# A change to a kernel

A Trainium2 kernel in Tile for eight cores. Each change is traced through the code before it is run; then its result is given, and at the end why.

## The kernel

This version passes the check below. Lines that stand in the diff are not repeated here, as marked.

~~~python
import numpy as np
import concourse.bass as bass
import concourse.tile as tile
from concourse import mybir
F32 = mybir.dt.float32
F16 = mybir.dt.float16
BF16 = mybir.dt.bfloat16
I32 = mybir.dt.int32
# ... lines 9 to 14 stand in the diff
def kernel(tc, ins, outs):
    nc = tc.nc
    x, txt = ins["x"], ins["txt"]
    out = outs[0]
    p = np.arange(16)[None, :]
# ... lines 20 to 98 stand in the diff
        h_sb = cp.tile([128, 9, 64], F32, name="h_sb")
        h1 = cp.tile([128, 9, 64], F32, name="h1")
        obs = {
            0: cp.tile([128, 5, 64], BF16, name="ob0"),
            2: cp.tile([128, 2, 64], BF16, name="ob2"),
# ... lines 104 to 120 stand in the diff
                    nc.vector.tensor_copy(dst, src)
                else:
                    nc.scalar.copy(dst, src)
# ... lines 124 to 179 stand in the diff
            nc.tensor.matmul(qk_t[:, 32:64], lhsT=wk2, rhs=tcols, start=True, stop=True)
            for h in range(4):
                r = slice(32 * h, 32 * h + 32)
# ... lines 183 to 281 stand in the diff
            nc.vector.reciprocal(rc[0:P, 0:4 * n], ov[:, :, 16])
            on = wk.tile([128, 4, 64], F16, name=f"on{c}", tag="on")
# ... lines 284 to 303 stand in the diff
            z = wk.tile([128, 4, 8], F32, name=f"z{c}", tag="z")
# ... lines 305 to 310 stand in the diff
            nc.vector.tensor_scalar(dn[0:P, 0:n], th[0:P, 0:n], -1.0, 1.0, op0=ALU.mult, op1=ALU.add)
            nc.vector.reciprocal(dn[0:P, 0:n], dn[0:P, 0:n])
            nc.vector.scalar_tensor_tensor(th[0:P, 0:n], th[0:P, 0:n], 1.0, dn[0:P, 0:n], op0=ALU.add, op1=ALU.mult)
            sm = wk.tile([128, 4], F32, name=f"sm{c}", tag="sm")
            nc.vector.tensor_reduce(sm[0:P, 0:n], th[0:P, 0:n], axis=AX.X, op=ALU.add)
            nc.vector.reciprocal(sm[0:P, 0:n], sm[0:P, 0:n])
            nc.vector.tensor_tensor(th[0:P, 0:n], th[0:P, 0:n], mk[0:P, 0:n], op=ALU.mult)
# ... lines 318 to 360 stand in the diff
            F = 320 if c == 0 else 64 * n
            every = cp.tile([128, 8, F], BF16, name=f"every{c}")
            with tc.collective(replica_groups=[list(range(8))], shared_outs=[every[:]], sems=1) as cc:
                (recv,) = cc.sems
                inc = cc.remote_dma_broadcast_einops(every[:], obs[c][:].rearrange("p t d -> p (t d)"), remote_sem=recv, repeat="R p f -> S p R f")
                cc.wait_inc(recv, inc, acquire=[every[:]])
            for q in range(n // 2):
                for a in range(2):
# ... lines 369 to 409 stand in the diff
~~~

## The check

Each version is built for the chip and then run in the instruction-level simulator with its race detector on. The run must end, and the outputs must be finite and agree with the reference within bounds. A version can fail by a data race, a semaphore race, a deadlock, NaN or inf, wrong values, a read of memory that it has not written, or a refusal by the build. The simulator fills memory that was never written with NaN and refuses most reads of bytes that still belong to an earlier tile. Tile gives a tile its slot at its first write; tiles of one tag take their slots in the order in which the code first writes them, while other ready work may be reordered; a deadlock over slots is found when the kernel is built.

## Change 1, to the kernel above

~~~diff
--- before.py
+++ after.py
@@ -9,6 +9,8 @@
 ALU = mybir.AluOpType
 ACTF = mybir.ActivationFunctionType
 AX = mybir.AxisListType
+ENG = mybir.EngineType
+SAFE = (74.0 / 64.0) ** 2
 def input_shard_spec():
     m = ("core_a", "core_b", "hbm")
     return {"x": (m, None, None, None), "txt": (m, None, None)}
@@ -20,79 +22,93 @@
     f = np.arange(9)[:, None]
     ang = 2 * np.pi * f * p / 16
     dft_np = np.concatenate([np.cos(ang) / 4, -np.sin(ang) / 4], 0).astype(np.float16)
-    const_np = np.zeros((128, 272), np.float16)
-    const_np[0:64, 144:208] = const_np[0:64, 208:272] = np.eye(64) - 1.0 / 64
+    const_np = np.zeros((128, 324), np.float16)
     const_np[:, 0:128] = np.eye(128)
-    const_np[0:18, 128:144] = dft_np
+    const_np[0:64, 128:192] = const_np[0:64, 192:256] = np.eye(64) - 1.0 / 64
+    const_np[0:64, 256:320] = np.kron(np.eye(4), np.ones((16, 16)))
+    const_np[0:64, 320:324] = np.kron(np.eye(4), np.ones((16, 1)))
+    c_dft = nc.inline_tensor(dft_np, name="c_dft")
     c_const = nc.inline_tensor(const_np, name="c_const")
     with (
         tc.sbuf_pool(name="const", bufs=1) as cp,
         tc.sbuf_pool(name="work", bufs=2) as wk,
-        tc.sbuf_pool(name="pp", bufs=5) as ppool,
+        tc.sbuf_pool(name="pp", bufs=4) as ppool,
         tc.psum_pool(name="ps", bufs=2) as ps,
         tc.psum_pool(name="pm", bufs=3) as pm,
         tc.psum_pool(name="po", bufs=1) as po,
+        tc.manual_schedule(engines={ENG.PE, ENG.Activation, ENG.DVE, ENG.SP}),
     ):
+        eps = cp.tile([128, 1], F32, name="eps")
+        nc.vector.memset(eps[:], 1e-5)
+        warm = cp.tile([128, 1], F32, name="warm")
+        nc.scalar.activation(warm[:], eps[:], ACTF.Sqrt)
+        dft = cp.tile([18, 16], F16, name="dft")
+        nc.sync.dma_start(out=dft[:], in_=c_dft[:, :])
         wf = cp.tile([18, 64, 64], BF16, name="wf")
         nc.sync.dma_start(out=wf[:], in_=ins["L0_tok_W"][:, :].rearrange("d (r c) -> r d c", r=18))
-        cst = cp.tile([128, 272], F16, name="cst")
-        nc.scalar.dma_start(out=cst[:], in_=c_const[:, :])
+        cst = cp.tile([128, 324], F16, name="cst")
+        nc.gpsimd.dma_start(out=cst[:], in_=c_const[:, :])
         ident = cst[:, 0:128]
-        dft = cst[0:18, 128:144]
-        cen = cst[0:64, 144:272]
+        cen = cst[0:64, 128:256]
+        hmask = cst[0:64, 256:320]
+        hsel = cst[0:64, 320:324]
+        wqkv = cp.tile([64, 3, 64], BF16, name="wqkv")
+        nc.gpsimd.dma_start(out=wqkv[:], in_=ins["L0_attn_w_qkv"][:, :].rearrange("(s r) c -> r s c", s=3))
+        tx = cp.tile([32, 64], BF16, name="tx")
+        nc.gpsimd.dma_start(out=tx[:], in_=txt[0])
         xs = cp.tile([128, 17, 4, 64], BF16, name="xs")
         xv = x[0].rearrange("c (n h j) v -> h c n (j v)", n=16, h=2, j=4)
         xsf = xs[:].rearrange("p n j v -> p n (j v)")
         for lo, hi in ((0, 5), (5, 9), (9, 16)):
             for h in range(2):
-                eng = nc.sync if h == 0 else nc.scalar
-                eng.dma_start(out=xsf[64 * h:64 * h + 64, lo:hi], in_=xv[h][:, lo:hi])
-        wqkv = cp.tile([64, 3, 64], BF16, name="wqkv")
-        nc.gpsimd.dma_start(out=wqkv[:], in_=ins["L0_attn_w_qkv"][:, :].rearrange("(s r) c -> r s c", s=3))
-        tx = cp.tile([32, 64], BF16, name="tx")
-        nc.gpsimd.dma_start(out=tx[:], in_=txt[0])
+                nc.sync.dma_start(out=xsf[64 * h:64 * h + 64, lo:hi], in_=xv[h][:, lo:hi])
+        w1r = cp.tile([64, 1024], BF16, name="w1r")
+        b1r = cp.tile([1, 1024], BF16, name="b1r")
+        nc.sync.dma_start(out=w1r[:].rearrange("k (e m) -> k e m", e=8), in_=ins["L0_ffn_W1"][:, :, :].rearrange("e k m -> k e m"))
+        nc.sync.dma_start(out=b1r[:].rearrange("k (e m) -> k e m", e=8), in_=ins["L0_ffn_b1"][:, :].unsqueeze(0))
         wpn = cp.tile([64, 64], BF16, name="wpn")
         nc.sync.dma_start(out=wpn[:], in_=ins["L0_attn_w_proj"][:, :])
         wpa = cp.tile([65, 64], BF16, name="wpa")
         nc.sync.dma_start(out=wpa[64:65, :], in_=ins["L0_attn_b_proj"][:].unsqueeze(0))
-        w1r = cp.tile([64, 1032], BF16, name="w1r")
-        b1r = cp.tile([1, 1032], BF16, name="b1r")
-        nc.gpsimd.dma_start(out=w1r[:, 0:1024].rearrange("k (e m) -> k e m", e=8), in_=ins["L0_ffn_W1"][:, :, :].rearrange("e k m -> k e m"))
-        nc.sync.dma_start(out=w1r[:, 1024:1032], in_=ins["L0_ffn_gate_w"][:, :])
-        nc.sync.dma_start(out=b1r[:, 0:1024].rearrange("k (e m) -> k e m", e=8), in_=ins["L0_ffn_b1"][:, :].unsqueeze(0))
-        nc.sync.dma_start(out=b1r[:, 1024:1032], in_=ins["L0_ffn_gate_b"][:].unsqueeze(0))
+        gwa = cp.tile([65, 8], BF16, name="gwa")
+        nc.sync.dma_start(out=gwa[0:64, :], in_=ins["L0_ffn_gate_w"][:, :])
+        nc.sync.dma_start(out=gwa[64:65, :], in_=ins["L0_ffn_gate_b"][:].unsqueeze(0))
         w2 = cp.tile([128, 8, 64], BF16, name="w2")
         nc.sync.dma_start(out=w2[:], in_=ins["L0_ffn_W2"][:, :, :].rearrange("e k m -> k e m"))
         b2 = cp.tile([8, 64], BF16, name="b2")
         nc.sync.dma_start(out=b2[:], in_=ins["L0_ffn_b2"][:, :])
-        eps = cp.tile([128, 1], F32, name="eps")
-        nc.vector.memset(eps[:], 1e-5)
-        warm = cp.tile([128, 1], F32, name="warm")
-        nc.scalar.activation(warm[:], eps[:], ACTF.Sqrt)
-        on64 = cp.tile([1, 128], BF16, name="on64")
-        nc.gpsimd.memset(on64[:], 1.0 / 64)
         wqT = cp.tile([64, 4, 32], BF16, name="wqT")
         wkT = cp.tile([64, 4, 32], BF16, name="wkT")
-        wvT = cp.tile([64, 64], BF16, name="wvT")
         nc.vector.memset(wqT[:], 0.0)
         nc.vector.memset(wkT[:], 0.0)
-        va = cp.tile([128, 8, 4, 17], F16, name="va")
-        nc.gpsimd.memset(va[:, :, :, 16:17], 1.0)
         vbd = cp.tile([128, 4, 17], F16, name="vbd")
         nc.vector.memset(vbd[:], 0.0)
         kbd = cp.tile([128, 4, 32], BF16, name="kbd")
         nc.vector.memset(kbd[:], 0.0)
         qbd = cp.tile([128, 4, 32], BF16, name="qbd")
         nc.vector.memset(qbd[:], 0.0)
+        nmx = cp.tile([128, 1056], BF16, name="nmx")
+        nc.vector.memset(nmx[:], 0.0)
+        kone = cp.tile([128, 1], F32, name="kone")
+        nc.vector.memset(kone[:], 0.0)
+        for h in range(4):
+            nc.vector.memset(kone[32 * h:32 * h + 1, :], 1.0)
+        on64 = cp.tile([1, 128], BF16, name="on64")
+        nc.gpsimd.memset(on64[:], 1.0 / 64)
+        va = cp.tile([128, 8, 4, 17], F16, name="va")
+        nc.gpsimd.memset(va[:, :, :, 16:17], 1.0)
         for h in range(4):
             nc.gpsimd.memset(vbd[32 * h:32 * h + 32, h, 16:17], 1.0)
-        identb = cp.tile([128, 128], BF16, name="identb")
-        nc.vector.tensor_copy(identb[:], ident)
+        wvT = cp.tile([64, 64], BF16, name="wvT")
+        for h in range(2):
+            nc.gpsimd.tensor_copy(xs[64 * h:64 * h + 64, 16], xs[64:128, 15, 3:4, :].to_broadcast([64, 4, 64]))
         oT = cp.tile([65, 1056], F16, name="oT")
         nc.gpsimd.memset(oT[64:65, :], 1.0)
+        x2g = cp.tile([65, 1056], F16, name="x2g")
+        nc.gpsimd.memset(x2g[64:65, :], 1.0)
+        identb = cp.tile([128, 128], BF16, name="identb")
         x2T = cp.tile([128, 1056], F16, name="x2T")
         w1c = cp.tile([128, 8, 128], F16, name="w1c")
-        gwc = cp.tile([64, 8], F16, name="gwc")
         hnT = cp.tile([64, 1056], F16, name="hnT")
         q_sb = cp.tile([128, 1024], BF16, name="q_sb")
         k_sb = cp.tile([128, 1024], BF16, name="k_sb")
@@ -104,17 +120,58 @@
             3: cp.tile([128, 2, 64], BF16, name="ob3"),
         }
         nc.gpsimd.memset(obs[0][:, 4, :], 0.0)
-        def misc(shape, dt, name, pool=None):
-            pool = pool or pm
-            return pool.tile(shape, dt, tag="s" if pool is ps else "m", name=name)
+        def misc(shape, dt, name):
+            return pm.tile(shape, dt, tag="m", name=name)
+        def stats(src, n, tag):
+            P = src.shape[0]
+            st = wk.tile([128, 4, 6], F32, name="st" + tag, tag="st")
+            mv = wk.tile([128, 4, 2], F32, name="mv" + tag, tag="mv", bufs=4)
+            for i in range(n):
+                nc.vector.bn_stats(st[:P, i, :], src[:, i, :])
+            for i in range(n):
+                nc.vector.bn_aggr(mv[:P, i, :], st[:P, i, :])
+            return mv
+        def rstd_act(mv, P, n, tag):
+            v = wk.tile([128, 4], F32, name="v" + tag, tag="v")
+            y = wk.tile([128, 4], F32, name="y" + tag, tag="y", bufs=4)
+            nc.scalar.activation(v[:P, :n], mv[:P, :n, 1], ACTF.Sqrt, bias=eps[:P])
+            nc.vector.reciprocal(y[:P, :n], v[:P, :n])
+            return y
+        def rstd_dve(mv, P, n, tag):
+            v = wk.tile([128, 4], F32, name="v" + tag, tag="v")
+            y = wk.tile([128, 4], F32, name="y" + tag, tag="y", bufs=4)
+            t = wk.tile([128, 4], F32, name="t" + tag, tag="t")
+            ti = wk.tile([128, 4], I32, name="ti" + tag, tag="ti")
+            nc.vector.tensor_scalar(v[:P, :n], mv[:P, :n, 1], 1e-5, None, op0=ALU.add)
+            nc.vector.tensor_scalar(ti[:P, :n], v[:P, :n].bitcast(I32), 1, None, op0=ALU.logical_shift_right)
+            nc.vector.tensor_scalar(y[:P, :n].bitcast(I32), ti[:P, :n], -1.0, float(0x5F3759DF), op0=ALU.mult, op1=ALU.add)
+            for _ in range(2):
+                nc.vector.tensor_tensor(t[:P, :n], y[:P, :n], y[:P, :n], op=ALU.mult)
+                nc.vector.scalar_tensor_tensor(t[:P, :n], t[:P, :n], -0.5, v[:P, :n], op0=ALU.mult, op1=ALU.mult)
+                nc.vector.scalar_tensor_tensor(y[:P, :n], t[:P, :n], 1.5, y[:P, :n], op0=ALU.add, op1=ALU.mult)
+            return y
+        def apply(src, dst, mv, y, i0, n):
+            P = src.shape[0]
+            for i in range(n):
+                d, sr = dst[:, i], src[:, i, :]
+                if len(d.shape) == 3:
+                    sr = sr.unsqueeze(1).to_broadcast([P, 2, 64])
+                nc.vector.tensor_scalar(d, sr, mv[:P, i0 + i, 0:1], y[:P, i0 + i:i0 + i + 1], op0=ALU.subtract, op1=ALU.mult)
+        def transposes(src, n, tag):
+            P = src.shape[0]
+            tp = misc([64, 512], F16, "tp" + tag)
+            for i in range(n):
+                nc.tensor.transpose(tp[:, i * P:(i + 1) * P], src[:, i, :], ident[0:P, 0:P])
+            return tp
         M = cp.tile([128, 2, 4, 64], F16, name="M")
         mp = misc([128, 32, 16], F32, "mp")
         for dd in range(32):
-            nc.tensor.matmul(mp[:, dd, :], lhsT=wf[:, 2 * dd:2 * dd + 2, :].rearrange("r a c -> r (a c)"), rhs=dft, start=True, stop=True)
+            nc.tensor.matmul(mp[:, dd, :], lhsT=wf[:, 2 * dd:2 * dd + 2, :].rearrange("r a c -> r (a c)"), rhs=dft[:], start=True, stop=True)
         mpv = mp[:].rearrange("p d (b h j) -> p h d b j", b=2, h=2, j=4)
-        Mv = M[:].rearrange("p b j (d t) -> p t d b j", t=2)
-        for d2 in range(2):
-            for h in range(2):
+        Mv = M[:].rearrange("p b j (d t) -> p t h d b j" if False else "p b j (d t) -> p t d b j", t=2)
+        nc.vector.tensor_copy(identb[:], ident)
+        for h in range(2):
+            for d2 in range(2):
                 src = mpv[64 * d2:64 * d2 + 64, h]
                 dst = Mv[64 * h:64 * h + 64, d2]
                 if d2 == 0:
@@ -124,56 +181,124 @@
         wt = misc([64, 4, 64], BF16, "wt")
         for s in range(3):
             nc.tensor.transpose(wt[:, s, :], wqkv[:, s, :], identb[0:64, 0:64])
-        nc.tensor.transpose(wt[:, 3, :], wpn[:], identb[0:64, 0:64])
         nc.vector.tensor_scalar(wqT[:, :, 1:17], wt[:, 0, :].rearrange("p (h d) -> p h d", h=4), 0.25, None, op0=ALU.mult)
         nc.vector.tensor_copy(wkT[:, :, 1:17], wt[:, 1, :].rearrange("p (h d) -> p h d", h=4))
-        nc.vector.tensor_copy(wvT[:], wt[:, 2, :])
-        nc.vector.tensor_copy(wpa[0:64, :], wt[:, 3, :])
-        def layernorm(src, dst, n, tag, act):
-            P = src.shape[0]
-            st = wk.tile([128, 4, 6], F32, name="st" + tag, tag="st")
-            mv = wk.tile([128, 4, 2], F32, name="mv" + tag, tag="mv")
-            for i in range(n):
-                nc.vector.bn_stats(st[:P, i, :], src[:, i, :])
-            for i in range(n):
-                nc.vector.bn_aggr(mv[:P, i, :], st[:P, i, :])
-            v = wk.tile([128, 4], F32, name="v" + tag, tag="v")
-            y = wk.tile([128, 4], F32, name="y" + tag, tag="y")
-            if act:
-                nc.scalar.activation(v[:P, :n], mv[:P, :n, 1], ACTF.Sqrt, bias=eps[:P])
-                nc.vector.reciprocal(y[:P, :n], v[:P, :n])
-                if tag == "f1":
-                    nc.scalar.activation(warm[:], v[:, 0:1], ACTF.Exp)
-            else:
-                t = wk.tile([128, 4], F32, name="t" + tag, tag="t")
-                ti = wk.tile([128, 4], I32, name="ti" + tag, tag="ti")
-                nc.vector.tensor_scalar(v[:P, :n], mv[:P, :n, 1], 1e-5, None, op0=ALU.add)
-                nc.vector.tensor_scalar(ti[:P, :n], v[:P, :n].bitcast(I32), 1, None, op0=ALU.logical_shift_right)
-                nc.vector.tensor_scalar(y[:P, :n].bitcast(I32), ti[:P, :n], -1.0, float(0x5F3759DF), op0=ALU.mult, op1=ALU.add)
-                for _ in range(2):
-                    nc.vector.tensor_tensor(t[:P, :n], y[:P, :n], y[:P, :n], op=ALU.mult)
-                    nc.vector.scalar_tensor_tensor(t[:P, :n], t[:P, :n], -0.5, v[:P, :n], op0=ALU.mult, op1=ALU.mult)
-                    nc.vector.scalar_tensor_tensor(y[:P, :n], t[:P, :n], 1.5, y[:P, :n], op0=ALU.add, op1=ALU.mult)
-            for i in range(n):
-                d, sr = dst[:, i], src[:, i, :]
-                if len(d.shape) == 3:
-                    sr = sr.unsqueeze(1).to_broadcast([P, 2, 64])
-                nc.vector.tensor_scalar(d, sr, mv[:P, i, 0:1], y[:P, i:i + 1], op0=ALU.subtract, op1=ALU.mult)
-        def transpose_to(dstT, c0, src, n, tag, pool=None):
-            P = src.shape[0]
-            tp = misc([64, 512], F16, "tp" + tag, pool)
-            for i in range(n):
-                nc.tensor.transpose(tp[:, i * P:(i + 1) * P], src[:, i, :], ident[0:P, 0:P])
-            nc.vector.tensor_copy(dstT[0:64, c0:c0 + n * P], tp[:, 0:n * P])
         wq2 = wqT[:].rearrange("p h d -> p (h d)")
         wk2 = wkT[:].rearrange("p h d -> p (h d)")
+        gr = misc([64, 2, 64], F32, "gr")
+        for i, w in enumerate((wqT, wkT)):
+            wd = cp.tile([64, 64], BF16, name=f"wd{i}")
+            nc.gpsimd.tensor_copy(wd[:].rearrange("p (h d) -> p h d", h=4), w[:, :, 1:17])
+            nc.tensor.matmul(gr[:, i, :], lhsT=wd[:], rhs=wd[:], start=True, stop=True)
+        nc.vector.tensor_copy(wvT[:], wt[:, 2, :])
+        nc.vector.tensor_copy(h_sb[0:32, 8, :], tx[:])
+        mvt = stats(h_sb[0:32, 8:9, :], 1, "t")
+        yt = rstd_act(mvt, 32, 1, "t")
+        hnt = wk.tile([32, 1, 64], F16, name="hnt", tag="hnt")
+        def tokens(c, hp, i0):
+            for t in range(2):
+                for a in range(2):
+                    k = 0
+                    for b in range(2):
+                        for j in range(4):
+                            nc.tensor.matmul(hp[64 * a:64 * a + 64, i0 + t, :], lhsT=xs[:, 4 * c + 2 * a + t + b, j, :], rhs=M[:, b, j, :], start=(k == 0), stop=(k == 7))
+                            k += 1
+        hp01 = misc([128, 4, 64], F32, "hp01")
+        tokens(0, hp01, 0)
+        tokens(1, hp01, 2)
+        gk = cp.tile([64, 64], F32, name="gk")
+        nc.vector.tensor_tensor(gk[:], gr[:, 1, :], hmask, op=ALU.mult)
+        nc.vector.tensor_tensor(gk[:], gr[:, 0, :], gk[:], op=ALU.mult)
+        rs = cp.tile([64, 1], F32, name="rs")
+        nc.vector.tensor_reduce(rs[:], gk[:], axis=AX.X, op=ALU.add)
+        hself = cp.tile([64, 4], F32, name="hself")
+        nc.gpsimd.tensor_copy(hself[:], hsel)
+        apply(h_sb[0:32, 8:9, :], hnt[:], mvt, yt, 0, 1)
+        fs = misc([1, 4], F32, "fs")
+        nc.tensor.matmul(fs[:], lhsT=rs[:], rhs=hself[:], start=True, stop=True)
+        fm = cp.tile([1, 1], F32, name="fm")
+        nc.vector.tensor_reduce(fm[:], fs[:], axis=AX.X, op=ALU.max)
+        flag = cp.tile([1, 1], I32, name="flag")
+        nc.vector.tensor_scalar(flag[:], fm[:], SAFE, None, op0=ALU.is_gt)
+        unsafe = nc.values_load(flag[0:1, 0:1], engines=(ENG.PE, ENG.DVE), min_val=0, max_val=1)
+        mv01 = stats(hp01[:], 4, "f01")
+        nc.scalar.copy(h_sb[:, 0:4, :], hp01[:])
+        y01 = rstd_act(mv01, 128, 4, "f01")
+        nc.scalar.activation(warm[:], eps[:], ACTF.Exp)
+        hn01 = wk.tile([128, 4, 64], F16, name="hn01", tag="hn")
+        apply(hp01[:], hn01[:], mv01, y01, 0, 4)
+        we = ps.tile([128, 2, 512], F32, tag="s", name="we")
+        for j in range(2):
+            nc.tensor.matmul(we[:, j, :], lhsT=cen, rhs=w1r[:, 512 * j:512 * j + 512], start=True, stop=False)
+            nc.tensor.matmul(we[:, j, :], lhsT=on64[:], rhs=b1r[:, 512 * j:512 * j + 512], start=False, stop=True)
+        nc.scalar.copy(w1c[:].rearrange("p e m -> p (e m)"), we[:].rearrange("p j m -> p (j m)"))
+        tpt = transposes(hnt[:], 1, "t")
+        nc.vector.tensor_copy(hnT[:, 1024:1056], tpt[:, 0:32])
+        def row_maxima():
+            hnB = cp.tile([64, 1056], F16, name="hnB")
+            qB = cp.tile([128, 1056], BF16, name="qB")
+            kB = cp.tile([128, 1056], BF16, name="kB")
+            hc = cp.tile([128, 2, 64], F32, name="hcB")
+            hb = cp.tile([128, 2, 64], F16, name="hbB")
+            for c in range(4):
+                hp = misc([128, 2, 64], F32, f"hpB{c}")
+                tokens(c, hp, 0)
+                nc.vector.tensor_copy(hc[:], hp[:])
+                mv = stats(hc[:], 2, f"B{c}")
+                y = rstd_dve(mv, 128, 2, f"B{c}")
+                apply(hc[:], hb[:], mv, y, 0, 2)
+                tp = transposes(hb[:], 2, f"B{c}")
+                nc.vector.tensor_copy(hnB[:, 256 * c:256 * c + 256], tp[:, 0:256])
+            nc.vector.tensor_copy(hnB[:, 1024:1056], hnT[:, 1024:1056])
+            for lo in (0, 352, 704):
+                qk = ps.tile([128, 2, 512], F32, tag="s", name=f"qkB{lo}")
+                nc.tensor.matmul(qk[:, 0, 0:352], lhsT=wq2, rhs=hnB[:, lo:lo + 352], start=True, stop=True)
+                nc.tensor.matmul(qk[:, 1, 0:352], lhsT=wk2, rhs=hnB[:, lo:lo + 352], start=True, stop=True)
+                nc.vector.tensor_copy(qB[:, lo:lo + 352], qk[:, 0, 0:352])
+                nc.vector.tensor_copy(kB[:, lo:lo + 352], qk[:, 1, 0:352])
+            nm = cp.tile([128, 4, 32], BF16, name="nmB")
+            nc.vector.memset(nm[:], 0.0)
+            ma = cp.tile([128, 2], F32, name="maB")
+            for t in range(9):
+                P = 32 if t == 8 else 128
+                for h in range(4):
+                    r = slice(32 * h, 32 * h + 32)
+                    lq = qB[r, 128 * t:128 * t + P]
+                    s = ps.tile([128, 2, 512], F32, tag="s", name=f"sB{t}_{h}")
+                    for j in range(2):
+                        nc.tensor.matmul(s[0:P, j, :], lhsT=lq, rhs=kB[r, 512 * j:512 * j + 512], start=True, stop=True)
+                    s2 = misc([128, 32], F32, f"sxB{t}_{h}")
+                    nc.tensor.matmul(s2[0:P], lhsT=lq, rhs=kB[r, 1024:1056], start=True, stop=True)
+                    nc.vector.tensor_reduce(ma[0:P, 0:1], s[0:P].rearrange("p a b -> p (a b)"), axis=AX.X, op=ALU.max)
+                    nc.vector.tensor_reduce(ma[0:P, 1:2], s2[0:P], axis=AX.X, op=ALU.max)
+                    nc.vector.tensor_tensor(ma[0:P, 0:1], ma[0:P, 0:1], ma[0:P, 1:2], op=ALU.max)
+                    nc.vector.tensor_scalar(nm[0:P, h, 0:1], ma[0:P, 0:1], -1.0, None, op0=ALU.mult)
+                nt = misc([128, 128], BF16, f"ntB{t}")
+                nc.tensor.transpose(nt[:, 0:P], nm[0:P].rearrange("p h d -> p (h d)"), identb[0:P, 0:P])
+                nc.vector.tensor_copy(nmx[:, 128 * t:128 * t + P], nt[:, 0:P])
+        with tc.If(unsafe > 0):
+            row_maxima()
+        def front_T(c, hn):
+            tp = transposes(hn, 2, f"f{c}")
+            nc.vector.tensor_copy(hnT[:, 256 * c:256 * c + 256], tp[:, 0:256])
+        def front_qk(c, act):
+            cols = slice(256 * c, 256 * c + 256)
+            qk = misc([128, 2, 256], F32, f"qk{c}")
+            nc.tensor.matmul(qk[:, 0, :], lhsT=wq2, rhs=hnT[:, cols], start=True, stop=True)
+            nc.tensor.matmul(qk[:, 1, :], lhsT=wk2, rhs=hnT[:, cols], start=True, stop=True)
+            if act:
+                nc.scalar.activation(k_sb[:, cols], qk[:, 1, :], ACTF.Identity, bias=kone[:])
+            nc.vector.tensor_tensor(q_sb[:, cols], qk[:, 0, :], nmx[:, cols], op=ALU.add)
+            if not act:
+                nc.vector.tensor_scalar(k_sb[:, cols], qk[:, 1, :], kone[:], None, op0=ALU.add)
+        def front_v(c):
+            vp = misc([128, 2, 64], F32, f"vp{c}")
+            for t in range(2):
+                nc.tensor.matmul(vp[:, t, :], lhsT=hnT[:, 256 * c + 128 * t:256 * c + 128 * t + 128], rhs=wvT[:], start=True, stop=True)
+            nc.vector.tensor_copy(va[:, 2 * c:2 * c + 2, :, 0:16], vp[:].rearrange("p t (h d) -> p t h d", h=4))
         kbd2 = kbd[:].rearrange("p h d -> p (h d)")
         qbd2 = qbd[:].rearrange("p h d -> p (h d)")
         def front_text():
-            nc.vector.tensor_copy(h_sb[0:32, 8, :], tx[:])
-            hnt = wk.tile([32, 1, 64], F16, name="hnt", tag="hnt")
-            layernorm(h_sb[0:32, 8:9, :], hnt[:], 1, "t", True)
-            transpose_to(hnT, 1024, hnt[:], 1, "t")
             qk_t = misc([128, 128], F32, "qk_t")
             tcols = hnT[:, 1024:1056]
             nc.tensor.matmul(qk_t[:, 0:32], lhsT=wq2, rhs=tcols, start=True, stop=True)
@@ -183,99 +308,95 @@
                 nc.tensor.matmul(qk_t[r, 64:80], lhsT=tcols, rhs=wvT[:, 16 * h:16 * h + 16], start=True, stop=True)
             for h in range(4):
                 r = slice(32 * h, 32 * h + 32)
-                nc.vector.tensor_copy(qbd[r, h, :], qk_t[r, 0:32])
-                nc.vector.tensor_copy(kbd[r, h, :], qk_t[r, 32:64])
+                nc.vector.tensor_tensor(qbd[r, h, :], qk_t[r, 0:32], nmx[r, 1024:1056], op=ALU.add)
+                nc.vector.tensor_scalar(kbd[r, h, :], qk_t[r, 32:64], kone[r], None, op0=ALU.add)
                 nc.vector.tensor_copy(vbd[r, h, 0:16], qk_t[r, 64:80])
-        def front(c):
-            pool = pm
-            if c == 3:
-                for h in range(2):
-                    nc.gpsimd.tensor_copy(xs[64 * h:64 * h + 64, 16], xs[64:128, 15, 3:4, :].to_broadcast([64, 4, 64]))
-            hp = misc([128, 2, 64], F32, f"hp{c}", pool)
-            for t in range(2):
-                for a in range(2):
-                    k = 0
-                    for b in range(2):
-                        for j in range(4):
-                            nc.tensor.matmul(hp[64 * a:64 * a + 64, t, :], lhsT=xs[:, 4 * c + 2 * a + t + b, j, :], rhs=M[:, b, j, :], start=(k == 0), stop=(k == 7))
-                            k += 1
-            hc = h_sb[:, 2 * c:2 * c + 2, :]
-            if c < 2:
-                nc.scalar.copy(hc, hp[:])
-            else:
-                nc.vector.tensor_copy(hc, hp[:])
-            hn = wk.tile([128, 2, 64], F16, name=f"hn{c}", tag="hn")
-            layernorm(hc, hn[:], 2, f"f{c}", c < 2)
-            transpose_to(hnT, 256 * c, hn[:], 2, f"f{c}", pool)
-            cols = hnT[:, 256 * c:256 * c + 256]
-            qk = misc([128, 2, 256], F32, f"qk{c}", pool)
-            nc.tensor.matmul(qk[:, 0, :], lhsT=wq2, rhs=cols, start=True, stop=True)
-            nc.tensor.matmul(qk[:, 1, :], lhsT=wk2, rhs=cols, start=True, stop=True)
-            if c < 2:
-                nc.scalar.copy(q_sb[:, 256 * c:256 * c + 256], qk[:, 0, :])
-            else:
-                nc.vector.tensor_copy(q_sb[:, 256 * c:256 * c + 256], qk[:, 0, :])
-            nc.vector.tensor_copy(k_sb[:, 256 * c:256 * c + 256], qk[:, 1, :])
-            vp = misc([128, 2, 64], F32, f"vp{c}", pool)
-            for t in range(2):
-                nc.tensor.matmul(vp[:, t, :], lhsT=hnT[:, 256 * c + 128 * t:256 * c + 128 * t + 128], rhs=wvT[:], start=True, stop=True)
-            nc.vector.tensor_copy(va[:, 2 * c:2 * c + 2, :, 0:16], vp[:].rearrange("p t (h d) -> p t h d", h=4))
+            wp = misc([64, 64], BF16, "wp")
+            nc.tensor.transpose(wp[:], wpn[:], identb[0:64, 0:64])
+            nc.vector.tensor_copy(wpa[0:64, :], wp[:])
+        def gen_front23():
+            mv = stats(h_sb[:, 4:8, :], 4, "f23")
+            yield
+            y = rstd_dve(mv, 128, 4, "f23")
+            hn = wk.tile([128, 4, 64], F16, name="hn23", tag="hn")
+            apply(h_sb[:, 4:8, :], hn[:], mv, y, 0, 4)
+            yield
+            for c in (2, 3):
+                front_T(c, hn[:, 2 * c - 4:2 * c - 2, :])
+                yield
+                front_qk(c, False)
+                yield
+                front_v(c)
+                yield
+            front_text()
         T0 = {0: 0, 2: 4, 3: 6, 1: 8}
         NT = {0: 4, 2: 2, 3: 2, 1: 1}
         COL = {0: 0, 2: 512, 3: 768, 1: 1024}
         o_ps = {}
         started = set()
-        def o_of(c):
+        def av(c, idx, lhsT, rhs):
             if c not in o_ps:
                 o_ps[c] = po.tile([128, 4, 4, 17], F32, tag="o", name=f"o{c}")
-            return o_ps[c]
-        def av(c, dst, lhsT, rhs):
-            nc.tensor.matmul(dst, lhsT=lhsT, rhs=rhs, start=c not in started, stop=False, skip_group_check=True)
+            nc.tensor.matmul(o_ps[c][idx], lhsT=lhsT, rhs=rhs, start=c not in started, stop=False, skip_group_check=True)
             started.add(c)
-        def attn(c, qt, nq, kts):
-            w = 128 * nq
-            for hp in range(2):
-                s = ps.tile([128, 2, 512], F32, tag="s", name=f"s{c}_{qt}_{kts[0]}_{hp}")
+        class Unit:
+            def __init__(self, c, qt, nq, kts, hp):
+                self.a = (c, qt, nq, kts, hp)
+            def S(self):
+                c, qt, nq, kts, hp = self.a
+                w = 128 * nq
+                self.s = ps.tile([128, 2, 512], F32, tag="s", name=f"s{c}_{qt}_{kts[0]}_{hp}")
                 for j in range(2):
                     r = slice(64 * hp + 32 * j, 64 * hp + 32 * j + 32)
                     for ki, kt in enumerate(kts):
-                        nc.tensor.matmul(s[:, j, w * ki:w * ki + w], lhsT=k_sb[r, 128 * kt:128 * kt + 128], rhs=q_sb[r, 128 * qt:128 * qt + w], start=True, stop=True)
-                pt = ppool.tile([128, 2, 512], BF16, tag="pt", name=f"p{c}_{qt}_{kts[0]}_{hp}")
-                nc.scalar.activation(pt[:], s[:], ACTF.Exp)
-                o = o_of(c)
+                        nc.tensor.matmul(self.s[:, j, w * ki:w * ki + w], lhsT=k_sb[r, 128 * kt:128 * kt + 128], rhs=q_sb[r, 128 * qt:128 * qt + w], start=True, stop=True)
+            def E(self):
+                c, qt, nq, kts, hp = self.a
+                self.p = ppool.tile([128, 2, 512], BF16, tag="pt", name=f"p{c}_{qt}_{kts[0]}_{hp}")
+                nc.scalar.activation(self.p[:], self.s[:], ACTF.Exp)
+            def AV(self):
+                c, qt, nq, kts, hp = self.a
+                w = 128 * nq
                 for j in range(2):
                     h = 2 * hp + j
                     for ki, kt in enumerate(kts):
                         for t in range(nq):
-                            av(c, o[:, qt + t - T0[c], h, :], pt[:, j, w * ki + 128 * t:w * ki + 128 * t + 128], va[:, kt, h, :])
-        def attn_txtkeys(c):
-            w = 128 * NT[c]
-            s = ps.tile([128, 512], F32, tag="s", name=f"sx{c}")
-            nc.tensor.matmul(s[:, 0:w], lhsT=kbd2, rhs=q_sb[:, COL[c]:COL[c] + w], start=True, stop=True)
-            pt = ppool.tile([128, 512], BF16, tag="pt", name=f"px{c}")
-            nc.scalar.activation(pt[:, 0:w], s[:, 0:w], ACTF.Exp)
-            for t in range(NT[c]):
-                av(c, o_of(c)[:, t, :, :], pt[:, 128 * t:128 * t + 128], vbd[:])
-        def attn_txtq():
-            c = 1
-            o = o_of(c)
-            s = ps.tile([128, 8, 128], F32, tag="s", name="st")
-            for kt in range(8):
-                nc.tensor.matmul(s[:, kt, :], lhsT=k_sb[:, 128 * kt:128 * kt + 128], rhs=qbd2, start=True, stop=True)
-            pt = ppool.tile([128, 8, 128], BF16, tag="pt", name="ptx")
-            nc.scalar.activation(pt[:], s[:], ACTF.Exp)
-            s2 = ps.tile([128, 128], F32, tag="s", name="stt")
-            nc.tensor.matmul(s2[:], lhsT=kbd2, rhs=qbd2, start=True, stop=True)
-            pt2 = ppool.tile([128, 128], BF16, tag="pt", name="ptt")
-            nc.scalar.activation(pt2[:], s2[:], ACTF.Exp)
-            for h in range(4):
+                            av(c, np.s_[:, qt + t - T0[c], h, :], self.p[:, j, w * ki + 128 * t:w * ki + 128 * t + 128], va[:, kt, h, :])
+        class TextKeys:
+            def __init__(self, c):
+                self.c = c
+            def S(self):
+                c = self.c
+                w = 128 * NT[c]
+                self.s = ps.tile([128, 512], F32, tag="s", name=f"sx{c}")
+                nc.tensor.matmul(self.s[:, 0:w], lhsT=kbd2, rhs=q_sb[:, COL[c]:COL[c] + w], start=True, stop=True)
+            def E(self):
+                w = 128 * NT[self.c]
+                self.p = ppool.tile([128, 512], BF16, tag="pt", name=f"px{self.c}")
+                nc.scalar.activation(self.p[:, 0:w], self.s[:, 0:w], ACTF.Exp)
+            def AV(self):
+                for t in range(NT[self.c]):
+                    av(self.c, np.s_[:, t, :, :], self.p[:, 128 * t:128 * t + 128], vbd[:])
+        class TextQueries:
+            def S(self):
+                self.s = ps.tile([128, 8, 128], F32, tag="s", name="st")
                 for kt in range(8):
-                    av(c, o[0:32, 0, h, :], pt[:, kt, 32 * h:32 * h + 32], va[:, kt, h, :])
-                av(c, o[0:32, 0, h, :], pt2[:, 32 * h:32 * h + 32], vbd[:, h, :])
-        cws, cwTs = {}, {}
+                    nc.tensor.matmul(self.s[:, kt, :], lhsT=k_sb[:, 128 * kt:128 * kt + 128], rhs=qbd2, start=True, stop=True)
+                self.s2 = misc([128, 128], F32, "stt")
+                nc.tensor.matmul(self.s2[:], lhsT=kbd2, rhs=qbd2, start=True, stop=True)
+            def E(self):
+                self.p = ppool.tile([128, 8, 128], BF16, tag="pt", name="ptx")
+                nc.scalar.activation(self.p[:], self.s[:], ACTF.Exp)
+                self.p2 = ppool.tile([128, 128], BF16, tag="ptt", name="ptt", bufs=1)
+                nc.scalar.activation(self.p2[:], self.s2[:], ACTF.Exp)
+            def AV(self):
+                for h in range(4):
+                    for kt in range(8):
+                        av(1, np.s_[0:32, 0, h, :], self.p[:, kt, 32 * h:32 * h + 32], va[:, kt, h, :])
+                    av(1, np.s_[0:32, 0, h, :], self.p2[:, 32 * h:32 * h + 32], vbd[:, h, :])
+        cws = {}
         def post(c):
             n, P, t0, col = NT[c], (32 if c == 1 else 128), T0[c], COL[c]
-            last = c == 3
             o = o_ps[c]
             rc = wk.tile([128, 16], F32, name=f"rc{c}", tag="rc")
             ov = o[0:P, 0:n].rearrange("p t h d -> p (t h) d")
@@ -284,20 +405,31 @@
             nc.vector.tensor_tensor(
                 on[0:P, 0:n].rearrange("p t (h d) -> p (t h) d", h=4), ov[:, :, 0:16],
                 rc[0:P, 0:4 * n].unsqueeze(2).to_broadcast([P, 4 * n, 16]), op=ALU.mult)
-            transpose_to(oT, col, on[0:P, 0:n], n, f"o{c}")
+            yield
+            tp = transposes(on[0:P, 0:n], n, f"o{c}")
+            nc.vector.tensor_copy(oT[0:64, col:col + n * P], tp[:, 0:n * P])
+            yield
             pj = misc([128, 4, 64], F32, f"pj{c}")
             for t in range(n):
                 nc.tensor.matmul(pj[0:P, t, :], lhsT=oT[:, col + P * t:col + P * t + P], rhs=wpa[:], start=True, stop=True)
-            nc.vector.tensor_tensor(h1[0:P, t0:t0 + n, :], pj[0:P, 0:n, :], h_sb[0:P, t0:t0 + n, :], op=ALU.add)
+            h1c = h1[0:P, t0:t0 + n, :]
+            nc.vector.tensor_tensor(h1c, pj[0:P, 0:n, :], h_sb[0:P, t0:t0 + n, :], op=ALU.add)
+            mv = stats(h1c, n, f"p{c}")
+            yield
+            y = rstd_dve(mv, P, n, f"p{c}")
+            yield
             xn = wk.tile([128, 4, 2, 64], F16, name=f"xn{c}", tag="xn")
-            layernorm(h1[0:P, t0:t0 + n, :], xn[0:P, 0:n], n, f"p{c}", False)
+            apply(h1c, xn[0:P, 0:n], mv, y, 0, n)
+            yield
             tx2 = misc([128, 512], F16, f"tx{c}")
             for i in range(n):
                 nc.tensor.transpose(tx2[:, i * P:(i + 1) * P], xn[0:P, i].rearrange("p a d -> p (a d)"), ident[0:P, 0:P])
             nc.vector.tensor_scalar(x2T[:, col:col + n * P], tx2[:, 0:n * P], 1.0, None, op0=ALU.add)
+            nc.vector.tensor_copy(x2g[0:64, col:col + n * P], tx2[0:64, 0:n * P])
+            yield
             g = misc([128, 4, 8], F32, f"g{c}")
             for t in range(n):
-                nc.tensor.matmul(g[0:P, t, :], lhsT=x2T[0:64, col + P * t:col + P * t + P], rhs=gwc[:], start=True, stop=True)
+                nc.tensor.matmul(g[0:P, t, :], lhsT=x2g[:, col + P * t:col + P * t + P], rhs=gwa[:], start=True, stop=True)
             m8 = wk.tile([128, 4, 8], F32, name=f"m8{c}", tag="m8")
             for t in range(n):
                 nc.vector.max(m8[0:P, t, :], g[0:P, t, :])
@@ -305,6 +437,7 @@
             nc.vector.tensor_tensor(z[0:P, 0:n], g[0:P, 0:n], m8[0:P, 0:n, 0:1].to_broadcast([P, n, 8]), op=ALU.subtract)
             mk = wk.tile([128, 4, 8], F32, name=f"mk{c}", tag="mk")
             nc.vector.tensor_tensor(mk[0:P, 0:n], g[0:P, 0:n], m8[0:P, 0:n, 1:2].to_broadcast([P, n, 8]), op=ALU.is_ge)
+            yield
             th = wk.tile([128, 4, 8], F32, name=f"th{c}", tag="th")
             nc.scalar.activation(th[0:P, 0:n], z[0:P, 0:n], ACTF.Tanh, scale=0.5)
             dn = wk.tile([128, 4, 8], F32, name=f"dn{c}", tag="dn")
@@ -318,43 +451,48 @@
             cw = cp.tile([128, 4, 8], F16, name=f"cw{c}")
             nc.vector.tensor_tensor(cw[0:P, 0:n], th[0:P, 0:n], sm[0:P, 0:n].unsqueeze(2).to_broadcast([P, n, 8]), op=ALU.mult)
             cws[c] = cw
+            yield
             ct = misc([8, 512], F16, f"ct{c}")
             for t in range(n):
                 nc.tensor.transpose(ct[:, P * t:P * t + P], cw[0:P, t, :], ident[0:P, 0:P])
-            cwT = cp.tile([8, 512], F16, name=f"cwT{c}")
+            cwT = wk.tile([8, 512], F16, name=f"cwT{c}", tag="cwT")
             nc.vector.tensor_copy(cwT[:, 0:n * P], ct[:, 0:n * P])
-            cwTs[c] = cwT
-        def expert_weights():
-            we = ps.tile([128, 2, 512], F32, tag="s", name="we")
-            for j in range(2):
-                nc.tensor.matmul(we[:, j, :], lhsT=cen, rhs=w1r[:, 512 * j:512 * j + 512], start=True, stop=False)
-                nc.tensor.matmul(we[:, j, :], lhsT=on64[:], rhs=b1r[:, 512 * j:512 * j + 512], start=False, stop=True)
-            wg = misc([128, 8], F32, "wg")
-            nc.tensor.matmul(wg[:], lhsT=cen, rhs=w1r[:, 1024:1032], start=True, stop=False)
-            nc.tensor.matmul(wg[:], lhsT=on64[:], rhs=b1r[:, 1024:1032], start=False, stop=True)
-            w1f = w1c[:].rearrange("p e m -> p (e m)")
-            nc.vector.tensor_copy(w1f, we[:].rearrange("p j m -> p (j m)"))
-            nc.vector.tensor_copy(gwc[:], wg[0:64, :])
-        def moe(c, t):
-            P, t0, col = (32 if c == 1 else 128), T0[c], COL[c]
-            cols = slice(col + P * t, col + P * t + P)
-            s = ps.tile([128, 2, 4, 128], F32, tag="s", name=f"m{c}_{t}")
-            for e in range(8):
-                j = e % 2
-                nc.tensor.matmul(s[:, j, e // 2, 0:P], lhsT=w1c[64 * j:64 * j + 64, e, :], rhs=x2T[64 * j:64 * j + 64, cols], start=True, stop=True)
-            hid = wk.tile([128, 2, 4, 128], BF16, name=f"hid{c}_{t}", tag="hid", bufs=3)
-            nc.scalar.activation(hid[:, :, :, 0:P], s[:, :, :, 0:P], ACTF.Gelu)
-            y = misc([128, 8, 64], F32, f"y{c}_{t}")
-            for e in range(8):
-                nc.tensor.matmul(y[0:P, e, :], lhsT=hid[:, e % 2, e // 2, 0:P], rhs=w2[:, e, :], start=True, stop=True)
-            ys = wk.tile([128, 8, 64], BF16, name=f"ys{c}_{t}", tag="ys", bufs=3)
-            nc.vector.tensor_tensor(ys[0:P], y[0:P], cws[c][0:P, t, :].unsqueeze(2).to_broadcast([P, 8, 64]), op=ALU.mult)
-            acc = misc([128, 64], F32, f"acc{c}_{t}")
-            nc.tensor.matmul(acc[0:P], lhsT=cwTs[c][:, P * t:P * t + P], rhs=b2[:], start=True, stop=False)
-            for e in range(8):
-                nc.tensor.matmul(acc[0:P], lhsT=identb[0:P, 0:P], rhs=ys[0:P, e, :], start=False, stop=(e == 7))
-            ob = obs[0][0:P, 4, :] if c == 1 else obs[c][:, t, :]
-            nc.vector.tensor_tensor(ob, acc[0:P], h1[0:P, t0 + t, :], op=ALU.add)
+            yield
+            bb = misc([128, 4, 64], F32, f"bb{c}")
+            for t in range(n):
+                nc.tensor.matmul(bb[0:P, t, :], lhsT=cwT[:, P * t:P * t + P], rhs=b2[:], start=True, stop=True)
+            nc.vector.tensor_tensor(h1c, bb[0:P, 0:n, :], h1c, op=ALU.add)
+        class Moe:
+            def __init__(self, c, t):
+                self.c, self.t, self.P, self.n = c, t, (32 if c == 1 else 128), f"{c}_{t}"
+            def up(self):
+                P, c0 = self.P, COL[self.c] + self.P * self.t
+                self.s = ps.tile([128, 2, 4, 128], F32, tag="s", name="m" + self.n)
+                for e in range(8):
+                    j = e % 2
+                    nc.tensor.matmul(self.s[:, j, e // 2, 0:P], lhsT=w1c[64 * j:64 * j + 64, e, :], rhs=x2T[64 * j:64 * j + 64, c0:c0 + P], start=True, stop=True)
+            def gelu(self):
+                P = self.P
+                self.hid = wk.tile([128, 2, 4, 128], BF16, name="hid" + self.n, tag="hid", bufs=5)
+                nc.scalar.activation(self.hid[:, :, :, 0:P], self.s[:, :, :, 0:P], ACTF.Gelu)
+            def down(self):
+                P = self.P
+                self.y = misc([128, 8, 64], F32, "y" + self.n)
+                for e in range(8):
+                    nc.tensor.matmul(self.y[0:P, e, :], lhsT=self.hid[:, e % 2, e // 2, 0:P], rhs=w2[:, e, :], start=True, stop=True)
+            def scale(self):
+                P = self.P
+                self.ys = wk.tile([128, 8, 64], BF16, name="ys" + self.n, tag="ys", bufs=3)
+                nc.vector.tensor_tensor(self.ys[0:P], self.y[0:P], cws[self.c][0:P, self.t, :].unsqueeze(2).to_broadcast([P, 8, 64]), op=ALU.mult)
+            def acc(self):
+                P = self.P
+                self.a = misc([128, 64], F32, "acc" + self.n)
+                for e in range(8):
+                    nc.tensor.matmul(self.a[0:P], lhsT=identb[0:P, 0:P], rhs=self.ys[0:P, e, :], start=(e == 0), stop=(e == 7))
+            def fin(self):
+                P, c, t = self.P, self.c, self.t
+                ob = obs[0][0:P, 4, :] if c == 1 else obs[c][:, t, :]
+                nc.vector.tensor_tensor(ob, self.a[0:P], h1[0:P, T0[c] + t, :], op=ALU.add)
         ovr = out[:, 0:1024, :].rearrange("r (v q a t) d -> q a v r (t d)", v=64, q=4, a=2, t=2)
         def ship(c):
             n = NT[c]
@@ -369,41 +507,93 @@
                     nc.sync.dma_start(out=ovr[T0[c] // 2 + q][a], in_=every[64 * a:64 * a + 64, :, 128 * q:128 * q + 128])
             if c == 0:
                 nc.sync.dma_start(out=out[:, 1024:1056, :].rearrange("r p d -> p r d"), in_=every[0:32, :, 256:320])
-        front_text()
-        front(0)
-        front(1)
-        expert_weights()
-        attn(0, 0, 2, (0, 1))
-        attn(0, 2, 2, (0, 1))
-        front(2)
-        attn(0, 0, 4, (2,))
-        attn(0, 0, 4, (3,))
-        attn_txtkeys(0)
-        front(3)
-        attn(0, 0, 4, (4,))
-        attn(0, 0, 4, (5,))
-        attn(0, 0, 4, (6,))
-        attn(0, 0, 4, (7,))
-        attn_txtq()
-        attn(2, 4, 2, (0, 1))
-        post(0)
-        post(1)
+        units = []
+        for kts in ((0, 1),):
+            units += [Unit(0, 0, 2, kts, 0), Unit(0, 0, 2, kts, 1), Unit(0, 2, 2, kts, 0), Unit(0, 2, 2, kts, 1)]
+        for kt in range(2, 8):
+            units += [Unit(0, 0, 4, (kt,), 0), Unit(0, 0, 4, (kt,), 1)]
+        units += [TextKeys(0)]
+        e0 = len(units)
+        units += [Unit(2, 4, 2, (0, 1), 0), Unit(2, 4, 2, (0, 1), 1), TextKeys(2)]
         for k in range(2, 8, 2):
-            attn(2, 4, 2, (k, k + 1))
-        attn_txtkeys(2)
-        attn(3, 6, 2, (0, 1))
-        post(2)
+            units += [Unit(2, 4, 2, (k, k + 1), 0), Unit(2, 4, 2, (k, k + 1), 1)]
+        e2 = len(units)
+        units += [TextQueries()]
+        e1 = len(units)
+        units += [Unit(3, 6, 2, (0, 1), 0), Unit(3, 6, 2, (0, 1), 1), TextKeys(3)]
         for k in range(2, 8, 2):
-            attn(3, 6, 2, (k, k + 1))
-        attn_txtkeys(3)
-        post(3)
-        for t in range(4):
-            moe(0, t)
-        moe(1, 0)
-        ship(0)
-        moe(2, 0)
-        moe(2, 1)
+            units += [Unit(3, 6, 2, (k, k + 1), 0), Unit(3, 6, 2, (k, k + 1), 1)]
+        front_T(0, hn01[:, 0:2, :])
+        front_T(1, hn01[:, 2:4, :])
+        front_qk(0, True)
+        units[0].S()
+        front_qk(1, False)
+        hp23 = misc([128, 4, 64], F32, "hp23")
+        tokens(2, hp23, 0)
+        tokens(3, hp23, 2)
+        nc.vector.tensor_copy(h_sb[:, 4:8, :], hp23[:])
+        units[0].E()
+        units[1].S()
+        units[1].E()
+        front_v(0)
+        front_v(1)
+        units[0].AV()
+        units[2].S()
+        fill = [gen_front23()]
+        nu = len(units)
+        for u in range(2, nu):
+            if u + 1 < nu:
+                units[u + 1].S()
+            units[u].E()
+            units[u - 1].AV()
+            if u == e0:
+                fill.append(post(0))
+            if u == e2:
+                fill.append(post(2))
+            if u == e1:
+                fill.append(post(1))
+            for g in list(fill):
+                if next(g, StopIteration) is StopIteration:
+                    fill.remove(g)
+        A = [Moe(1, 0)] + [Moe(0, t) for t in range(4)] + [Moe(2, 0), Moe(2, 1)]
+        B = [Moe(3, 0), Moe(3, 1)]
+        A[0].up()
+        units[-1].AV()
+        A[1].up()
+        while fill:
+            for g in list(fill):
+                if next(g, StopIteration) is StopIteration:
+                    fill.remove(g)
+        p3 = post(3)
+        next(p3)
+        all_ = A + B
+        na = len(A)
+        for i in range(na):
+            A[i].gelu()
+            if i < 7:
+                next(p3)
+            A[i].down()
+            if i + 2 < na + 2:
+                all_[i + 2].up()
+            A[i].scale()
+            if i > 0:
+                A[i - 1].acc()
+                A[i - 1].fin()
+            if i == 5:
+                ship(0)
+        A[-1].acc()
+        A[-1].fin()
         ship(2)
-        moe(3, 0)
-        moe(3, 1)
+        for m in B:
+            m.gelu()
+        for _ in p3:
+            pass
+        B[0].down()
+        B[0].scale()
+        B[1].down()
+        B[1].scale()
+        B[0].acc()
+        B[0].fin()
+        B[1].acc()
+        B[1].fin()
         ship(3)
~~~

### Trace

1. Diff order.
   - New names: `ENG`, `SAFE`.
   - Constants: `const_np` widened to 324 columns, with a separate `c_dft`.
   - Pools: `pp` has 4 buffers; `tc.manual_schedule` covers PE, Activation, DVE and SP.
   - Loads move queue. `gwa`, `nmx`, `kone` and `x2g` are new; `gwc` is gone.
   - `layernorm` splits into `stats`, `rstd_act`, `rstd_dve` and `apply`.
   - Weight Gram `gr`, then `fs`, `flag`, `values_load`, and `tc.If` around `row_maxima`.
   - The front end becomes `front_T/qk/v/text` and `gen_front23`. Attention becomes `Unit`, `TextKeys` and `TextQueries`; `post` becomes a generator; `Moe` is split into stages.
   - A hand-written issue order replaces the call list.

2. PSUM space. `ps` holds 2 tiles of 2x512 fp32 = 4 KiB each, so 4 banks. `pm` holds 3 tiles of at most 2 KiB, so 3 banks. `po` holds 272 fp32 = 1088 B, one bank. The total is 8 banks. The added SBUF tiles are about 2 KiB each per partition, which is small.

3. Constants. `ident` is 0:128, `cen` 128:256, `hmask` 256:320, `hsel` 320:324, matching the writes to `const_np`. `dft` is now its own [18,16] tile and `rhs=dft[:]` follows. `w1r` moves from the gpsimd queue to sync, where no cast is allowed. The neighbouring W2, gate and bias loads already reach BF16 tiles through sync; the dtype of W1 itself is not printed.

4. Does the early `xs` slot-16 copy read unwritten bytes? It reads `xs[64:128, 15, 3:4, :]`, and the x loads stand above it in the code, so the read depends on them. `tokens(3)` reaches index 12+2+1+1 = 16, which that copy fills.

5. Gate algebra. Old: `x2T` = xn+1 against centred weights plus b/64. New: `x2g` = xn with a ones row at partition 64, against `gwa` with the bias in row 64. The old form sums to xn·W + b because xn has mean zero; the new form is xn·W + b directly. `x2g[64:65]` is set by the gpsimd memset and `x2g[0:64]` by the copy from `tx2`, both before `g`.

6. Does the shift row change scores? `wqT` and `wkT` are zero outside 1:17, so row 32h of q and k is zero before the adds. Then q gains `nmx` and k gains 1 from `kone`. With the branch untaken, `nmx` is zero from its memset, so scores are unchanged. Taken, each query gets one constant, and the division by the ones column cancels it. `SAFE` bounds the score by about 74: exp(74) is near 1e32 and exp(-74) near 1e-32, both finite in fp32 and BF16.

7. The branch. `values_load` names PE and DVE. In `row_maxima`, `tokens`, `transposes` and the matmuls are PE; the copies, `stats`, `rstd_dve`, `apply` and reductions are DVE. No other engine appears. `nmx` is written there by DVE and read later by DVE. PSUM tiles taken inside are evacuated in the same trip. How the builder carries waits over an untaken branch is not shown and the Trainium skill does not say; a residual risk remains.

8. Operands. `gk` takes one PSUM input per instruction. `fs` multiplies fp32 by fp32. `bn_stats` and `apply` read `hp01` in PSUM on DVE, while ACT copies the same bank to `h_sb`. The Trainium skill's PSUM page makes simultaneous read-read a collision; Tile serializes same-bank pairs of two engines within a tensor. `kone` memsets start at partitions 0, 32, 64, 96.

9. Are k, q and v written before a unit issues? Units 0–3 use keys 0,1; 4–15 use kt 2 to 7 in pairs; 16 is `TextKeys(0)`; e0 = 17, e2 = 26, e1 = 27, nu = 36. `gen_front23` runs stats at u=2, rstd/apply at 3, T(2) at 4, qk(2) at 5, v(2) at 6, T(3) at 7, qk(3) at 8, v(3) at 9, text at 10. Unit 8 (kt 4) issues S at u=7, after qk(2); its AV is at u=9, after v(2). Unit 12 (kt 6) issues S at u=11 and AV at u=13. Text keys issue S at u=15. `units[0].S()` needs only columns 0:256, given by `front_qk(0, True)`. All producers are ahead.

10. Slot cycles in `ps`, where manual order could deadlock. Trip u issues S(u+1) before E(u), so it needs the slot of u-1, whose E is already issued. At the end `A[0].up()` takes unit 34's slot and `A[1].up()` unit 35's, both exponentiated. In the MoE loop `all_[i + 2].up()` follows `A[i].gelu()`. `pt` needs two of its four buffers, because AV(u-1) follows E(u).

11. The single `po` slot. o0's last AV is units[16] at u=17; `post(0)` reads it in that same trip. o2's first AV is at u=18. `post(2)` starts at u=26 after units[25].AV; o1 is first written at u=27, where `post(1)` then reads it; o3 starts at u=28. No trip writes ahead of its release. The first AV of each tile carries start; c=1 stays in quadrant 0, and o3 opens with 128 rows, clearing all four quadrants.

12. `pm` with 3 buffers. Every step of `post` evacuates its tile before yielding. `stt` lives from u=25 to u=26, beside one other tile. In the MoE loop y is released by `scale` and acc by `fin`, at most two at once. `hp01` is reusable after `apply`.

13. `post` has ten steps: x2T at step 6, cw at 8, bb at 10. `post(0)` runs u=17..26 and `post(2)` u=26..35, both complete. `post(1)` has nine steps by u=35, so x2T exists for `A[0].up()`, and `while fill` runs the tenth. `post(3)` takes one step before the loop and seven inside; x2T comes at i=4, while `Moe(3,0).up` is at i=5. Steps 9 and 10 run before `B[0].fin()`. Tags with 2 buffers (`on`, `xn`, `cwT`) hold only `post(2)` and `post(1)` together, after `post(0)` has ended.

14. b2 now enters through `bb` into `h1c`, before every `fin`, and the old `cwTs` matmul in acc is gone, so it is counted once. `acc` starts at e==0. `A[4].fin()` is at i=5, just ahead of `ship(0)`; text is `A[0]`, earlier. `ship(2)` and `ship(3)` follow their last `fin`.

15. Weighing. No printed line reads ahead of its writer, and the slot orders found are acyclic. The riskiest new access is PSUM and `nmx` around the conditional block; `nc.vector.memset(nmx[:], 0.0)` and the PE/DVE-only body close it as far as printed. The forecast is a pass, with doubt left for the builder's handling of the branch under manual order.

Verdict before the run: it passes the check (chance of passing: 73 in 100).

### Result

The version passed the check.

## Why change 1 passed

A near version read memory that it had not written, or went out of bounds:

~~~text
concourse.bass_interp.WorkerFailure: Worker process crashed during simulation: 1 (exit code 1), 2 (exit code 1), 3 (exit code 1), 4 (exit code 1), 5 (exit code 1), 6 (exit code 1), 7 (exit code 1), 8 (exit code 1)
Worker 1 raised RuntimeError: Attempt to read data for sbuf tensor k_sb_188 (id: 38) accessed memory that's uninitialized
(The other workers' errors are in this exception's `raised`, and on stderr.)
~~~

From that version to this one:

~~~diff
--- before.py
+++ after.py
@@ -316,10 +316,4 @@
             nc.vector.tensor_copy(wpa[0:64, :], wp[:])
         def gen_front23():
-            hp23 = misc([128, 4, 64], F32, "hp23")
-            tokens(2, hp23, 0)
-            nc.vector.tensor_copy(h_sb[:, 4:6, :], hp23[:, 0:2, :])
-            yield
-            tokens(3, hp23, 2)
-            nc.vector.tensor_copy(h_sb[:, 6:8, :], hp23[:, 2:4, :])
             mv = stats(h_sb[:, 4:8, :], 4, "f23")
             yield
@@ -327,6 +321,4 @@
             hn = wk.tile([128, 4, 64], F16, name="hn23", tag="hn")
             apply(h_sb[:, 4:8, :], hn[:], mv, y, 0, 4)
-            yield
-            yield
             yield
             for c in (2, 3):
@@ -537,4 +529,8 @@
         units[0].S()
         front_qk(1, False)
+        hp23 = misc([128, 4, 64], F32, "hp23")
+        tokens(2, hp23, 0)
+        tokens(3, hp23, 2)
+        nc.vector.tensor_copy(h_sb[:, 4:8, :], hp23[:])
         units[0].E()
         units[1].S()
~~~

The place that decides is the hand-written order of key production against score matmuls. Trip u runs `units[u + 1].S()` before the `fill` generators take their step. Unit 8, the first with kt 4, therefore reads `k_sb` columns 512:640 at the head of u=7. Those columns come from `front_qk(2)`. Here `gen_front23` runs stats at u=2, rstd and apply at 3, `front_T(2)` at 4 and `front_qk(2)` at 5, two trips ahead. Unit 12 (kt 6) reads at u=11, and `front_qk(3)` runs at 8.

The two-trip lead comes from `tokens(2, hp23, 0)`, `tokens(3, hp23, 2)` and the copy to `h_sb` standing before the loop, together with the single yield after `apply`. Dropping the two bare yields alone would put `front_qk(2)` at u=6, still ahead of the read; moving the `tokens` calls alone would put it at the end of u=7, behind the read.

In the near version, tokens(2) ran at u=2, tokens(3) with stats at 3, and apply at 4. Two bare yields used 5 and 6, which put `front_T(2)` at 7 and `front_qk(2)` at the end of u=8. Unit 8 had already read at u=7. The message names `k_sb` but no columns; in the code order unit 8's is the first read of `k_sb` columns that nothing has written. The rule is that a read issued in code before any writer of its bytes sees unwritten bytes; it comes from the code order and the message.

On a chip. No chip run of this version is shown, and a pass in the simulator leaves that open.

The trace in hindsight. The forecast was right, and step 9 decided it: its recount, qk(2) at u=5 against unit 8 at u=7, qk(3) at 8 against unit 12 at 11, holds.

Step 2 is false in "about 2 KiB each per partition": `nmx` and `x2g` take 2112 B each, but `kone` [128, 1] F32 takes 4 B. The recounts in steps 9 to 14 (36 units, ten `post` steps, `Moe(3, 0)` up at i=5) are correct.

Step 3 left the W1 dtype open, and step 7 left open how the builder treats the conditional. The pass settles both for the build and for the path that was run. Whether `row_maxima` was entered is not shown, so its taken path may be not run.

To carry over. When a manual software pipeline feeds later units from generators, number the trip of each producer step and of each consumer's first read, counting every bare yield and the order within a trip.
